# A change to a kernel

A Trainium2 kernel in raw Bass. Each change is traced through the code before it is run; then its result is given, and at the end why.

## The inputs

The reference program's inputs, by name, type and shape:

~~~text
x: float32 [128, 128, 256]
adj: float32 [128, 128]
L0_gnn_b: float32 [128]
L1_gnn_w_qkv: float32 [256, 768]
L1_gnn_w_proj: float32 [256, 256]
L1_gnn_b_proj: float32 [256]
L1_gnn_ln_gamma: float32 [256]
L1_gnn_ln_beta: float32 [256]
~~~

## The kernel

This version passes the check below. Parts that the changes do not touch are left out, as marked.

~~~python
from contextlib import ExitStack
import numpy as np
import concourse.bass as bass
from concourse import mybir
B, N, D = 128, 128, 256
H, HD = 8, 32
G = 4
STEPS = B // G
P = 128
DC = D // P
HC = P // HD
UNITS = G * DC
WS = 16.0
MS = 32.0
MASKED = -1e30
SCALE = float(HD) ** -0.5 / (WS * WS)
EPS = 1e-5
SC_SLOTS = 4
ROW_TILES = 4
SLOTS = 3
SUM_SEL = 2.0 ** -8
ROW_SEL = 2.0 ** -8
OS = WS * ROW_SEL / SUM_SEL
PAIR = 2 * DC
ACT_CONST = 6
DVE_CONST = 18
def build(nc, x, adj, bias0, w_qkv, w_proj, b_proj, gamma, beta, out):
    F32, F16, BF16 = mybir.dt.float32, mybir.dt.float16, mybir.dt.bfloat16
    ALU, ACT, AX = mybir.AluOpType, mybir.ActivationFunctionType, mybir.AxisListType
    with ExitStack() as ctx:
        def sb(name, shape, dt=F32):
            return ctx.enter_context(nc.sbuf_tensor(name, shape, dt))
        def ps(name, shape, dt=F32):
            return ctx.enter_context(nc.psum_tensor(name, shape, dt))
        def sem(name):
            return ctx.enter_context(nc.semaphore(name))
        adj_sb = sb("adj_sb", [P, N])
        w_sb = sb("w_sb", [P, DC, 3 * D])
# ... lines 39 to 45 left out
        w_hi = sb("w_hi", [P, DC, 3 * D], F16)
        w_lo = sb("w_lo", [P, DC, 3 * D], F16)
        adjT_hi = sb("adjT_hi", [P, N], F16)
        adjT_lo = sb("adjT_lo", [P, N], F16)
        mask_n = sb("mask_n", [P, 2, N], BF16)
        ident_rep = sb("ident_rep", [P, ROW_TILES, ROW_TILES, HD], BF16)
# ... lines 52 to 54 left out
        bp_rows = sb("bp_rows", [P, D], F16)
        bias_ones = sb("bias_ones", [P, P], F16)
        identf = sb("identf", [P, P])
        identb = sb("identb", [P, P], BF16)
# ... lines 59 to 96 left out
        o_sb = sb("o_sb", [P, G, D])
# ... lines 98 to 104 left out
        sc_ps = [ps(f"sc_ps{i}", [P, HC, N]) for i in range(SC_SLOTS)]
        a_ps = [ps(f"a_ps{i}", [P, G * N]) for i in range(2)]
        sum_ps = ps("sum_ps", [P, 4, N])
        pv_ps = ps("pv_ps", [P, PAIR, N])
        o_ps = sum_ps[:, 2:4].rearrange("p c n -> p (c n)")
        core_load = sem("core_load")
        adj_load = sem("adj_load")
        c_load = sem("c_load")
        pool_const = sem("pool_const")
        act_const = sem("act_const")
        dve_const = sem("dve_const")
# ... lines 116 to 123 left out
        hT_in = sem("hT_in")
# ... lines 125 to 130 left out
        v_ready = sem("v_ready")
        qk_psum = sem("qk_psum")
# ... lines 133 to 152 left out
        o_ready = sem("o_ready")
# ... lines 154 to 161 left out
        mask_psum = sem("mask_psum")
        mask_ready = sem("mask_ready")
# ... lines 164 to 166 left out
        def wait(eng, s, value):
            if value > 0:
                eng.wait_ge(s, value)
        def pipeline(step):
            for t in range(STEPS + 2):
                step(t, t % SLOTS, t < STEPS, 1 <= t <= STEPS, t >= 2, t + 1 < STEPS, t + 2 < STEPS, t + 3 < STEPS)
        block = ctx.enter_context(nc.Block())
        @block.sync
        def _(sp):
# ... lines 176 to 182 left out
            def copy_x(t):
                wait(sp, copied, 16 * t)
                nc.sync.dma_start(out.rearrange("(g b) n d -> g (b n) d", b=G)[t],
                                  x.rearrange("(g b) n d -> g (b n) d", b=G)[t]).then_inc(copied, 16)
            def load_x(t, par):
                wait(sp, h_ready, G * (t - 2))
                sp.wait_ge(x_loaded, 16 * t)
                nc.sync.dma_start(x_sb[:, par], xg[t]).then_inc(x_loaded, 16)
            def first_transposes():
                for part, ready in enumerate((hhi_ready, hlo_ready)):
                    sp.wait_ge(ready, G)
                    nc.sync.dma_start_transpose(hT[:, 0, part].rearrange("p b c n -> p (b c) n"),
                                                h_parts[:, 0, part].rearrange("p b d -> p (b d)")).then_inc(
                                                    hT_in if part else hT_first, 16)
            def transpose_h(t, par):
                wait(sp, v_psum, 2 * (t - 2))
                sp.wait_ge(hhi_ready, G * (t + 1))
                sp.wait_ge(hlo_ready, G * (t + 1))
                nc.sync.dma_start_transpose(hT[:, par].rearrange("p a b c n -> p (a b c) n"),
                                            h_parts[:, par].rearrange("p a b d -> p (a b d)")).then_inc(hT_in, 16)
            ORDER = ("C0 T0 X0").split()
            def step(t, k, a, e, d, prep, norm, load):
                for what in ORDER:
                    kind, i = what[0], int(what[1])
                    if kind == "C" and a:
                        copy_x(t)
                    elif kind == "T" and prep:
                        transpose_h(t + 1, (k + 1) % SLOTS)
                    elif kind == "X" and load:
                        load_x(t + 3, k)
            load_x(1, 1)
            first_transposes()
            load_x(2, 2)
            pipeline(step)
        @block.tensor
        def _(pe):
            pe.wait_ge(adj_load, 16)
            pe.wait_ge(pool_const, 1)
            nc.tensor.transpose(sc_ps[0][:, 0, :], adj_sb[:], identf[:]).then_inc(adjT_ps, 1)
            pe.wait_ge(act_const, 2)
            pe.wait_ge(dve_const, 3)
            def layer0(t, par, i):
                pe.wait_ge(qkhi_ready, 4 * t + 3 + i)
                pe.wait_ge(qklo_ready, 4 * t + 3 + i)
# ... lines 227 to 266 left out
            def mask_scores(t, j, e):
                if e:
                    pe.wait_ge(p_ready, UNITS * (t - 1) + HC * (j + 1))
                elif j == 1:
                    pe.wait_ge(smax_ready, HC)
                put_mask(mask_q)
            def scores(t, j):
                pe.wait_ge(qkhi_ready, 4 * t + 2 * j + 2)
                pe.wait_ge(qklo_ready, 4 * t + 2 * j + 2)
# ... lines 276 to 282 left out
            def transpose_max(t):
                pe.wait_ge(smax_twice, t + 1)
                nc.tensor.transpose(sc_ps[0][:, 0, :], smax[:].rearrange("p i s j b -> p (i s j b)"),
                                    identf[:]).then_inc(maxT_psum, 1)
            def mask_scores_T(g, j, a):
# ... lines 288 to 291 left out
                else:
                    pe.wait_ge(p_ready, UNITS * g + HC)
                put_mask(mask_k)
            def scores_T(g, j):
                for b in range(G):
                    for k, q in ((qk_hi, qk_hi), (qk_hi, qk_lo), (qk_lo, qk_hi)):
                        for i in range(HC):
                            head = slice(HD * i, HD * (i + 1))
# ... lines 300 to 306 left out
            def values(g, par, u):
# ... lines 308 to 311 left out
                if u == 0:
                    pe.wait_ge(p_ready, UNITS * (g + 1))
                    wait(pe, oT_ready, 2 * g)
                    wait(pe, rsum_ready, g)
                    wait(pe, o_ready, G * g)
                for i in range(HC):
                    h = HC * j + i
                    nc.tensor.matmul(pv_ps[HD * i:HD * (i + 1), u % PAIR], v_sb[:, par, b, HD * h:HD * (h + 1)],
# ... lines 320 to 324 left out
            def spread(g, i):
# ... lines 326 to 330 left out
                for n in range(PAIR):
                    mm = nc.tensor.matmul(pv_ps[:, n], sel_row[:, PAIR * i + n].rearrange("p h d -> p (h d)"), rpair[:],
                                          start=True, stop=True)
                mm.then_inc(r_psum, 1)
            def project_o(g, b):
                pe.wait_ge(ohi_ready, 2 * g + b // 2 + 1)
                pe.wait_ge(olo_ready, G * g + b + 1)
                wait(pe, o_ready, G * g + b)
                if b == 0:
                    pe.wait_ge(rsum_ready, g + 1)
                if g == 0 and b == 0:
                    pe.wait_ge(act_const, ACT_CONST)
                    pe.wait_ge(dve_const, DVE_CONST)
                nc.tensor.matmul(o_ps, bias_ones[:], bp_rows[:], start=True, stop=False)
                for k, (o, w) in enumerate(((oT_hi, wp_hi), (oT_hi, wp_lo), (oT_lo, wp_hi))):
                    for j in range(DC):
                        mm = nc.tensor.matmul(o_ps, o[:, b, j], w[:, j], start=False, stop=(k == 2 and j == DC - 1))
                mm.then_inc(o_psum, 1)
            ORDER = ("Q0 Y0 Y1 Y2 Y3 N0 E0 Q1 R0 Q2 K0 S0 R1 O0 Q3 O1 L0 N1 E1 O2 L1 O3 K1 S1 V0 V1 P0 P1 P2 P3 M0").split()
            def step(t, k, a, e, d, prep, norm, load):
                if t == 0:
                    pe.wait_ge(pool_const, 2)
                    pe.wait_ge(act_const, 3)
                    pe.wait_ge(dve_const, 5)
                    for way in range(2):
                        for c in range(ROW_TILES):
                            mm = nc.tensor.matmul(sc_ps[1 + way][:, c], ident_rep[:, c].rearrange("p r k -> p (r k)"),
                                                  mask_n[:, way], start=True, stop=True)
                        mm.then_inc(mask_psum, 1)
                    pe.wait_ge(mask_ready, 2)
                if t == 1:
                    pe.wait_ge(pool_const, 6)
                    pe.wait_ge(act_const, 4)
                for what in ORDER:
                    kind, i = what[0], int(what[1])
                    if kind == "L" and a:
                        layer0(t, k, i)
                    elif kind == "Q" and a:
                        project_qk(t, k, i)
                    elif kind == "V" and a:
                        project_v(t, k, i)
                    elif kind == "K" and a:
                        mask_scores(t, i, e)
                    elif kind == "S" and a:
                        scores(t, i)
                    elif kind == "M" and a:
                        transpose_max(t)
                    elif kind == "N" and e:
                        mask_scores_T(t - 1, i, a)
                    elif kind == "E" and e:
                        scores_T(t - 1, i)
                    elif kind == "P" and e:
                        values(t - 1, (k + 2) % SLOTS, i)
                    elif kind == "Y" and d:
                        values(t - 2, (k + 1) % SLOTS, PAIR + i)
                    elif kind == "R" and d:
                        spread(t - 2, i)
                    elif kind == "O" and d:
                        project_o(t - 2, i)
            pipeline(step)
        @block.scalar
        def _(act):
            def mask_constants():
                act.wait_ge(pool_const, 2)
                nc.scalar.activation(ident_rep[:], identb[:].rearrange("p (c k) -> p c k", k=HD).unsqueeze(2).to_broadcast(
                    [P, ROW_TILES, ROW_TILES, HD]), ACT.Copy).then_inc(act_const, 1)
            def row_constants():
                act.wait_ge(dve_const, 8)
                nc.scalar.activation(ms_sel[:], ms_rows[:].unsqueeze(2).to_broadcast([P, UNITS, N]), ACT.Copy,
                                     scale=MS / ROW_SEL).then_inc(act_const, 1)
            def later_constants():
                nc.scalar.activation(wp_hi[:], wp_sb[:], ACT.Copy, scale=WS).then_inc(act_const, 1)
                nc.scalar.activation(bp_parts[:, 0], bproj_sb[:], ACT.Copy).then_inc(act_const, 1)
            def rectify(t, par, b):
                if b == 0:
                    act.wait_ge(norm1, 4 * (t + 1))
                    wait(act, hlo_ready, G * t)
                nc.scalar.activation(h_sb[:, b], x_sb[:, par, b], ACT.Relu, bias=shift1[:, par, b:b + 1],
                                     scale=rstd1[:, par, b:b + 1]).then_inc(h_ready, 1)
            def h_high(t, par, b):
                act.wait_ge(h_ready, G * t + b + 1)
                if b == 0:
                    wait(act, a_psum, 2 * (t - 2))
                    wait(act, hT_in, 16 * (t - 2))
                nc.scalar.activation(h_parts[:, par, 0, b], h_sb[:, b], ACT.Copy).then_inc(hhi_ready, 1)
            def take_masks():
                for way, to in enumerate((mask_q, mask_k)):
                    act.wait_ge(mask_psum, way + 1)
                    nc.scalar.activation(to[:], sc_ps[1 + way][:], ACT.Copy).then_inc(mask_ready, 1)
            def layer0_numbers(t, par):
                act.wait_ge(amax_ready, 2 * (t + 1))
                wait(act, kept, t - 2)
                nc.scalar.activation(l0[:, par], amax[:], ACT.Relu, bias=bias0_sb[:, 0:1],
                                     scale=1.0 / WS).then_inc(l0_ready, 1)
            def take_v(t, par, i):
                act.wait_ge(v_psum, 2 * t + i + 1)
                nc.scalar.activation(v_sb[:, par, 2 * i:2 * i + 2].rearrange("p b d -> p (b d)"), a_ps[i][:],
                                     ACT.Copy).then_inc(v_ready, 1)
            def qk_high(t, c):
                act.wait_ge(qk_psum, 4 * t + c + 1)
                if c == 0:
                    wait(act, st_psum, DC * (t - 1))
                nc.scalar.activation(qk_hi[:, t % 2, c // 2, c % 2].rearrange("p b n -> p (b n)"), a_ps[c % 2][:],
                                     ACT.Copy).then_inc(qkhi_ready, 1)
            def max_high(t):
                act.wait_ge(maxT_psum, t + 1)
                wait(act, clo_ready, t)
                nc.scalar.activation(cpart[:], sc_ps[0][:, 0, :], ACT.Copy, scale=max_flag[:, 0:1]).then_inc(chi_ready, 1)
            def exps(g, u):
                j, i = u // HC, u % HC
                act.wait_ge(st_psum, DC * g + j + 1)
                if u == 0:
                    wait(act, pv_psum, UNITS * g)
                nc.scalar.activation(p_sb[:, j, i], sc_ps[i][:], ACT.Exp, scale=SCALE).then_inc(p_ready, 1)
            def take_pv(g, i):
                act.wait_ge(pv_psum, UNITS * g + PAIR * (i + 1))
                if i == 0:
                    wait(act, oT_ready, 2 * g)
                nc.scalar.activation(pv_sb[:, 2 * i:2 * i + 2].rearrange("p b c n -> p (b c) n"), pv_ps[:],
                                     ACT.Copy).then_inc(pv_ready, 1)
            def o_high(g, i):
                act.wait_ge(oT_ready, 2 * g + i + 1)
                if i == 0:
                    wait(act, o_psum, G * g)
                nc.scalar.activation(oT_hi[:, 2 * i:2 * i + 2], oT[:, 2 * i:2 * i + 2], ACT.Copy).then_inc(ohi_ready, 1)
            def take_o(g, b):
                act.wait_ge(o_psum, G * g + b + 1)
                if b == 0:
                    wait(act, tw_ready, G * g)
                nc.scalar.activation(o_sb[:, b], o_ps, ACT.Copy, scale=1.0 / (OS * WS)).then_inc(o_ready, 1)
            ORDER = ("Y0 Q0 E0 E1 E2 Q1 E3 C0 Q2 R0 R1 R2 O0 C1 R3 H0 Q3 H1 H2 H3 O1 E4 E5 O2 E6 E7 O3 V0 L0 A0 M0 V1").split()
            def step(t, k, a, e, d, prep, norm, load):
                if t == 1:
                    row_constants()
                    later_constants()
                for what in ORDER:
                    kind, i = what[0], int(what[1])
                    if kind == "L" and a:
                        layer0_numbers(t, k)
                    elif kind == "Q" and a:
                        qk_high(t, i)
                    elif kind == "V" and a:
                        take_v(t, k, i)
                    elif kind == "M" and a:
                        max_high(t)
                    elif kind == "E" and e:
                        exps(t - 1, i)
                    elif kind == "A" and e:
                        take_pv(t - 1, 0)
                    elif kind == "Y" and d:
                        take_pv(t - 2, 1)
                    elif kind == "O" and d:
                        take_o(t - 2, i)
                    elif kind == "C" and d:
                        o_high(t - 2, i)
                    elif kind == "R" and prep:
                        rectify(t + 1, (k + 1) % SLOTS, i)
                    elif kind == "H" and prep:
                        h_high(t + 1, (k + 1) % SLOTS, i)
            act.wait_ge(adjT_ps, 1)
            nc.scalar.activation(adjT_hi[:], sc_ps[0][:, 0, :], ACT.Copy, scale=WS).then_inc(act_const, 1)
            act.wait_ge(core_load, 16)
            nc.scalar.activation(w_hi[:], w_sb[:], ACT.Copy, scale=WS).then_inc(act_const, 1)
            for b in range(G):
                rectify(0, 0, b)
            for b in range(G):
                h_high(0, 0, b)
            mask_constants()
            take_masks()
            act.wait_ge(c_load, 16 * 5)
            pipeline(step)
        @block.vector
        def _(dve):
            nc.vector.memset(mhalf[:], -0.5).then_inc(dve_const, 1)
            def stats_x(t, par):
                dve.wait_ge(x_loaded, 16 * (t + 1))
                wait(dve, mv1_ready, G * t)
                for b in range(G):
                    nc.vector.bn_stats(st1[:, b], x_sb[:, par, b]).then_inc(stats1, 1)
            def aggregate_x(t):
                dve.wait_ge(stats1, G * (t + 1))
                wait(dve, norm1, 4 * t)
                for b in range(G):
                    nc.vector.bn_aggr(mv1[:, b], st1[:, b]).then_inc(mv1_ready, 1)
            def layer0_max(t, i):
                dve.wait_ge(a_psum, 2 * t + i + 1)
                if i == 0:
                    wait(dve, l0_ready, t)
                nc.vector.tensor_reduce(amax[:, 2 * i:2 * i + 2], a_ps[i][:].rearrange("p (b d) -> p b d", b=2), AX.X,
                                        ALU.max).then_inc(amax_ready, 1)
# ... lines 521 to 536 left out
            def repeat_max(t):
                dve.wait_ge(smax_ready, UNITS * (t + 1))
                nc.vector.tensor_copy(smax[:, :, 1], smax[:, :, 0]).then_inc(smax_twice, 1)
            def max_low(t):
                dve.wait_ge(chi_ready, t + 1)
                wait(dve, st_psum, DC * t)
                nc.vector.scalar_tensor_tensor(crow[:], sc_ps[0][:, 0, :], -1.0 / MS, cpart[:], ALU.mult,
                                               ALU.subtract).then_inc(clo_ready, 1)
# ... lines 545 to 565 left out
            def stats_o(g, b):
                dve.wait_ge(o_ready, G * g + b + 1)
                nc.vector.bn_stats(st2[:, b], o_sb[:, b]).then_inc(stats2, 1)
            def aggregate_o(g):
                dve.wait_ge(stats2, G * (g + 1))
                wait(dve, norm2, 4 * g)
                wait(dve, tw_ready, G * g)
                for b in range(G):
                    nc.vector.bn_aggr(mv2[:, b], st2[:, b]).then_inc(mv2_ready, 1)
            def finish(g, i):
                for b in (i // 2 * 2, i // 2 * 2 + 1):
# ... lines 577 to 582 left out
                    else:
# ... lines 584 to 586 left out
                        nc.vector.scalar_tensor_tensor(y_sb[:, b], t_sb[:, b], base2[:, b:b + 1], beta_sb[:],
                                                       ALU.add, ALU.add).then_inc(y_ready, 1)
            ORDER = ("I0 I1 Q0 I2 O0 Q1 Q2 O1 S0 S1 S2 S3 Q3 B0 X0 B1 B2 L0 B3 L1 G0 S4 S5 S6 S7 F0 U0 F1 F2 F3 X1 M0").split()
            def step(t, k, a, e, d, prep, norm, load):
                if t == 0:
                    row_constants()
                if t == 2:
                    later_constants()
                for what in ORDER:
                    kind, i = what[0], int(what[1])
                    if kind == "I" and d:
                        invert_sums(t - 2, i)
                    elif kind == "O" and d:
                        scale_o(t - 2, i)
                    elif kind == "B" and d:
                        stats_o(t - 2, i)
                    elif kind == "G" and d:
                        aggregate_o(t - 2)
                    elif kind == "F" and d:
                        finish(t - 2, i)
                    elif kind == "S" and a:
                        row_max(t, i)
                    elif kind == "U" and a:
                        repeat_max(t)
                    elif kind == "M" and a:
                        max_low(t)
                    elif kind == "L" and a:
                        layer0_max(t, i)
                    elif kind == "Q" and a:
                        qk_low(t, i)
                    elif kind == "X" and norm:
                        if i == 0:
                            stats_x(t + 2, (k + 2) % SLOTS)
                        else:
                            aggregate_x(t + 2)
            def split_core():
                dve.wait_ge(adjT_ps, 1)
                dve.wait_ge(act_const, 1)
                nc.vector.scalar_tensor_tensor(adjT_lo[:], sc_ps[0][:, 0, :], WS, adjT_hi[:], ALU.mult,
                                               ALU.subtract).then_inc(dve_const, 1)
                dve.wait_ge(core_load, 16)
                dve.wait_ge(act_const, 2)
                nc.vector.scalar_tensor_tensor(w_lo[:], w_sb[:], WS, w_hi[:], ALU.mult,
                                               ALU.subtract).then_inc(dve_const, 1)
            def mask_constants():
                nc.vector.tensor_scalar(mask_n[:, 0], adj_sb[:], 0.0, MASKED, ALU.is_equal, ALU.mult).then_inc(dve_const, 1)
                nc.vector.tensor_scalar(mask_n[:, 1], sc_ps[0][:, 0, :], 0.0, MASKED, ALU.is_equal,
                                        ALU.mult).then_inc(dve_const, 1)
            def row_constants():
                dve.wait_ge(pool_const, 6)
                nc.vector.tensor_reduce(lo_rows[:], lo_pick[:].rearrange("p h u -> p (h u)"), AX.X,
                                        ALU.add).then_inc(dve_const, 1)
                dve.wait_ge(dve_const, 6)
                nc.vector.tensor_scalar(max_flag[:], lo_rows[:], 1.0 / MS, 0.0, ALU.mult, ALU.add).then_inc(dve_const, 1)
                nc.vector.tensor_reduce(ms_rows[:], sel_row[:, :, :, 0], AX.X, ALU.add).then_inc(dve_const, 1)
            def later_constants():
                nc.vector.memset(bias_ones[:], OS * WS).then_inc(dve_const, 1)
                nc.vector.memset(bp_rows[:], 0.0).then_inc(dve_const, 1)
                dve.wait_ge(c_load, 16 * 5)
                dve.wait_ge(act_const, 5)
                nc.vector.scalar_tensor_tensor(wp_lo[:], wp_sb[:], WS, wp_hi[:], ALU.mult,
                                               ALU.subtract).then_inc(dve_const, 1)
                dve.wait_ge(act_const, 6)
                nc.vector.tensor_tensor(bproj_r1[:], bproj_sb[:], bp_parts[:, 0], ALU.subtract).then_inc(dve_const, 1)
                dve.wait_ge(dve_const, DVE_CONST - 6)
                nc.vector.tensor_copy(bp_parts[:, 1], bproj_r1[:]).then_inc(dve_const, 1)
                dve.wait_ge(dve_const, DVE_CONST - 5)
                nc.vector.tensor_tensor(bproj_r2[:], bproj_r1[:], bp_parts[:, 1], ALU.subtract).then_inc(dve_const, 1)
                dve.wait_ge(dve_const, DVE_CONST - 4)
                nc.vector.tensor_copy(bp_parts[:, 2], bproj_r2[:]).then_inc(dve_const, 1)
                dve.wait_ge(dve_const, DVE_CONST - 3)
                for i in range(3):
                    nc.vector.tensor_copy(bp_rows[HD * i:HD * i + 1], bp_parts[HD * i:HD * i + 1, i]).then_inc(dve_const, 1)
            stats_x(0, 0)
            aggregate_x(0)
            split_core()
            mask_constants()
            stats_x(1, 1)
            aggregate_x(1)
            pipeline(step)
        @block.gpsimd
        def _(pool):
            for i, m in enumerate((identf, identb)):
# ... lines 670 to 689 left out
            def o_low(g, b):
                pool.wait_ge(ohi_ready, 2 * g + b // 2 + 1)
                if b == 0:
                    wait(pool, o_psum, G * g)
                nc.gpsimd.tensor_tensor(oT_lo[:, b], oT[:, b], oT_hi[:, b], ALU.subtract).then_inc(olo_ready, 1)
# ... lines 695 to 704 left out
            def keep_l0(g, par):
                pool.wait_ge(l0_ready, g + 1)
                wait(pool, norm2, 4 * g)
                nc.gpsimd.tensor_scalar(l0_kept[:], l0[:, par], 1.0, 0.0, ALU.mult, ALU.add).then_inc(kept, 1)
            def widen(g, b):
                if b == 0:
                    pool.wait_ge(norm2, 4 * (g + 1))
                nc.gpsimd.tensor_scalar(w2_sb[:, b], gamma_sb[:], rstd2[:, b:b + 1], 1.0,
                                        ALU.mult, ALU.add).then_inc(w2_ready, 1)
            def store(g):
                pool.wait_ge(copied, 16 * (g + 1))
                pool.wait_ge(y_ready, G * (g + 1))
                nc.gpsimd.dma_start(og[g], y_sb[:], accum_op=ALU.add).then_inc(stored, 16)
            def later_constants():
# ... lines 719 to 726 left out
                for part in range(2):
                    nc.gpsimd.affine_select(out=sel_row[:], in_=sel_row[:], compare_op=ALU.not_equal, fill=ROW_SEL,
                                            base=-UNITS * part, pattern=[[-1, UNITS], [-HD, HC], [0, HD]],
                                            channel_multiplier=1).then_inc(pool_const, 1)
                    pool.wait_ge(pool_const, 4 + part)
                nc.gpsimd.affine_select(out=lo_pick[:], in_=lo_pick[:], compare_op=ALU.not_equal, fill=-1.0, base=-UNITS,
                                        pattern=[[-HD, HC], [-1, UNITS]], channel_multiplier=1).then_inc(pool_const, 1)
            ORDER = ("C0 C1 C2 C3 H0 H1 H2 H3 N0 W0 W1 W2 K0 W3 D0 X0").split()
            def step(t, k, a, e, d, prep, norm, load):
                if t == 1:
                    pool.wait_ge(c_load, 16 * 5)
                for what in ORDER:
                    kind, i = what[0], int(what[1])
                    if kind == "C" and d:
                        o_low(t - 2, i)
                    elif kind == "X" and norm:
                        invert_std_x(t + 2, (k + 2) % SLOTS)
                    elif kind == "H" and prep:
                        h_low(t + 1, (k + 1) % SLOTS, i)
                    elif kind == "N" and d:
                        normalise_o(t - 2)
                    elif kind == "K" and e:
                        keep_l0(t - 1, (k + 2) % SLOTS)
                    elif kind == "W" and d:
                        widen(t - 2, i)
                    elif kind == "D" and d:
                        store(t - 2)
            pool.wait_ge(dve_const, 1)
            invert_std_x(0, 0)
            for b in range(G):
                h_low(0, 0, b)
            invert_std_x(1, 1)
            later_constants()
            pipeline(step)
            pool.wait_ge(stored, 16 * STEPS)
_INS = ["x", "adj", "L0_gnn_b", "L1_gnn_w_qkv", "L1_gnn_w_proj", "L1_gnn_b_proj", "L1_gnn_ln_gamma", "L1_gnn_ln_beta"]
def kernel(**inputs):
# ... lines 764 to 767 left out
    for name in _INS:
        a = np.ascontiguousarray(inputs[name])
        arrays[f"in_{name}"] = a
        args.append(nc.dram_tensor(f"in_{name}", a.shape, mybir.dt.from_np(a.dtype), kind="ExternalInput").ap())
    out = nc.dram_tensor("out", (B, N, D), mybir.dt.float32, kind="ExternalOutput").ap()
# ... lines 773 to 776 left out
~~~

## The check

Each version is built for the chip and then run in the instruction-level simulator with its race detector on. The run must end, and the outputs must be finite and agree with the reference within bounds. A version can fail by a data race, a semaphore race, a deadlock, NaN or inf, wrong values, a read of memory that it has not written, or a refusal by the build. The simulator fills memory that was never written with NaN and refuses most reads of bytes that still belong to an earlier tile.

## Change 1, to the kernel above

~~~diff
--- before.py
+++ after.py
@@ -22,8 +22,9 @@
 ROW_SEL = 2.0 ** -8
 OS = WS * ROW_SEL / SUM_SEL
 PAIR = 2 * DC
-ACT_CONST = 6
-DVE_CONST = 18
+AWAKE = 26
+ACT_CONST = 5
+DVE_CONST = 19
 def build(nc, x, adj, bias0, w_qkv, w_proj, b_proj, gamma, beta, out):
     F32, F16, BF16 = mybir.dt.float32, mybir.dt.float16, mybir.dt.bfloat16
     ALU, ACT, AX = mybir.AluOpType, mybir.ActivationFunctionType, mybir.AxisListType
@@ -106,7 +107,8 @@
         a_ps = [ps(f"a_ps{i}", [P, G * N]) for i in range(2)]
         sum_ps = ps("sum_ps", [P, 4, N])
         pv_ps = ps("pv_ps", [P, PAIR, N])
-        o_ps = sum_ps[:, 2:4].rearrange("p c n -> p (c n)")
+        def o_ps(g, b):
+            return a_ps[b % 2][:, D:] if g == STEPS - 1 else sum_ps[:, 2:4].rearrange("p c n -> p (c n)")
         core_load = sem("core_load")
         adj_load = sem("adj_load")
         c_load = sem("c_load")
@@ -167,9 +169,15 @@
         def wait(eng, s, value):
             if value > 0:
                 eng.wait_ge(s, value)
-        def pipeline(step):
-            for t in range(STEPS + 2):
-                step(t, t % SLOTS, t < STEPS, 1 <= t <= STEPS, t >= 2, t + 1 < STEPS, t + 2 < STEPS, t + 3 < STEPS)
+        def phases(t):
+            return t % SLOTS, t < STEPS, 1 <= t <= STEPS, 2 <= t < STEPS + 2, t + 1 < STEPS, t + 2 < STEPS, t + 3 < STEPS
+        def pipeline(step, first, order, last):
+            for t in range(STEPS):
+                for what in (first if t == 0 else order):
+                    step(t, what[0], int(what[1]), *phases(t))
+            for what in last:
+                t = STEPS + len(what) - 2
+                step(t, what[0], int(what[1]), *phases(t))
         block = ctx.enter_context(nc.Block())
         @block.sync
         def _(sp):
@@ -201,26 +209,36 @@
                 nc.sync.dma_start_transpose(hT[:, par].rearrange("p a b c n -> p (a b c) n"),
                                             h_parts[:, par].rearrange("p a b d -> p (a b d)")).then_inc(hT_in, 16)
             ORDER = ("C0 T0 X0").split()
-            def step(t, k, a, e, d, prep, norm, load):
-                for what in ORDER:
-                    kind, i = what[0], int(what[1])
-                    if kind == "C" and a:
-                        copy_x(t)
-                    elif kind == "T" and prep:
-                        transpose_h(t + 1, (k + 1) % SLOTS)
-                    elif kind == "X" and load:
-                        load_x(t + 3, k)
+            FIRST = ("T0 X0 C0").split()
+            LAST = ()
+            def step(t, kind, i, k, a, e, d, prep, norm, load):
+                if kind == "C" and a:
+                    copy_x(t)
+                elif kind == "T" and prep:
+                    transpose_h(t + 1, (k + 1) % SLOTS)
+                elif kind == "X" and load:
+                    load_x(t + 3, k)
             load_x(1, 1)
             first_transposes()
             load_x(2, 2)
-            pipeline(step)
+            pipeline(step, FIRST, ORDER, LAST)
         @block.tensor
         def _(pe):
             pe.wait_ge(adj_load, 16)
             pe.wait_ge(pool_const, 1)
             nc.tensor.transpose(sc_ps[0][:, 0, :], adj_sb[:], identf[:]).then_inc(adjT_ps, 1)
+            pe.wait_ge(pool_const, 2)
             pe.wait_ge(act_const, 2)
-            pe.wait_ge(dve_const, 3)
+            pe.wait_ge(dve_const, 4)
+            for way in range(2):
+                for c in range(ROW_TILES):
+                    mm = nc.tensor.matmul(sc_ps[1 + way][:, c], ident_rep[:, c].rearrange("p r k -> p (r k)"),
+                                          mask_n[:, way], start=True, stop=True)
+                mm.then_inc(mask_psum, 1)
+            for _ in range(AWAKE):
+                nc.tensor.matmul(sc_ps[3][:], identb[:], identb[:].unsqueeze(1).to_broadcast([P, HC, P]),
+                                 start=True, stop=True)
+            pe.wait_ge(dve_const, 6)
             def layer0(t, par, i):
                 pe.wait_ge(qkhi_ready, 4 * t + 3 + i)
                 pe.wait_ge(qklo_ready, 4 * t + 3 + i)
@@ -269,6 +287,8 @@
                     pe.wait_ge(p_ready, UNITS * (t - 1) + HC * (j + 1))
                 elif j == 1:
                     pe.wait_ge(smax_ready, HC)
+                else:
+                    pe.wait_ge(mask_ready, 2)
                 put_mask(mask_q)
             def scores(t, j):
                 pe.wait_ge(qkhi_ready, 4 * t + 2 * j + 2)
@@ -293,6 +313,9 @@
                     pe.wait_ge(p_ready, UNITS * g + HC)
                 put_mask(mask_k)
             def scores_T(g, j):
+                if g == 0 and j == 0:
+                    pe.wait_ge(pool_const, 6)
+                    pe.wait_ge(act_const, 3)
                 for b in range(G):
                     for k, q in ((qk_hi, qk_hi), (qk_hi, qk_lo), (qk_lo, qk_hi)):
                         for i in range(HC):
@@ -313,7 +336,6 @@
                     pe.wait_ge(p_ready, UNITS * (g + 1))
                     wait(pe, oT_ready, 2 * g)
                     wait(pe, rsum_ready, g)
-                    wait(pe, o_ready, G * g)
                 for i in range(HC):
                     h = HC * j + i
                     nc.tensor.matmul(pv_ps[HD * i:HD * (i + 1), u % PAIR], v_sb[:, par, b, HD * h:HD * (h + 1)],
@@ -335,59 +357,52 @@
             def project_o(g, b):
                 pe.wait_ge(ohi_ready, 2 * g + b // 2 + 1)
                 pe.wait_ge(olo_ready, G * g + b + 1)
-                wait(pe, o_ready, G * g + b)
+                if g < STEPS - 1:
+                    wait(pe, o_ready, G * g + b)
+                elif b < 2:
+                    pe.wait_ge(v_ready, 2 * STEPS)
+                else:
+                    pe.wait_ge(o_ready, G * g + b - 1)
                 if b == 0:
                     pe.wait_ge(rsum_ready, g + 1)
                 if g == 0 and b == 0:
                     pe.wait_ge(act_const, ACT_CONST)
                     pe.wait_ge(dve_const, DVE_CONST)
-                nc.tensor.matmul(o_ps, bias_ones[:], bp_rows[:], start=True, stop=False)
+                nc.tensor.matmul(o_ps(g, b), bias_ones[:], bp_rows[:], start=True, stop=False)
                 for k, (o, w) in enumerate(((oT_hi, wp_hi), (oT_hi, wp_lo), (oT_lo, wp_hi))):
                     for j in range(DC):
-                        mm = nc.tensor.matmul(o_ps, o[:, b, j], w[:, j], start=False, stop=(k == 2 and j == DC - 1))
+                        mm = nc.tensor.matmul(o_ps(g, b), o[:, b, j], w[:, j], start=False, stop=(k == 2 and j == DC - 1))
                 mm.then_inc(o_psum, 1)
             ORDER = ("Q0 Y0 Y1 Y2 Y3 N0 E0 Q1 R0 Q2 K0 S0 R1 O0 Q3 O1 L0 N1 E1 O2 L1 O3 K1 S1 V0 V1 P0 P1 P2 P3 M0").split()
-            def step(t, k, a, e, d, prep, norm, load):
-                if t == 0:
-                    pe.wait_ge(pool_const, 2)
-                    pe.wait_ge(act_const, 3)
-                    pe.wait_ge(dve_const, 5)
-                    for way in range(2):
-                        for c in range(ROW_TILES):
-                            mm = nc.tensor.matmul(sc_ps[1 + way][:, c], ident_rep[:, c].rearrange("p r k -> p (r k)"),
-                                                  mask_n[:, way], start=True, stop=True)
-                        mm.then_inc(mask_psum, 1)
-                    pe.wait_ge(mask_ready, 2)
-                if t == 1:
-                    pe.wait_ge(pool_const, 6)
-                    pe.wait_ge(act_const, 4)
-                for what in ORDER:
-                    kind, i = what[0], int(what[1])
-                    if kind == "L" and a:
-                        layer0(t, k, i)
-                    elif kind == "Q" and a:
-                        project_qk(t, k, i)
-                    elif kind == "V" and a:
-                        project_v(t, k, i)
-                    elif kind == "K" and a:
-                        mask_scores(t, i, e)
-                    elif kind == "S" and a:
-                        scores(t, i)
-                    elif kind == "M" and a:
-                        transpose_max(t)
-                    elif kind == "N" and e:
-                        mask_scores_T(t - 1, i, a)
-                    elif kind == "E" and e:
-                        scores_T(t - 1, i)
-                    elif kind == "P" and e:
-                        values(t - 1, (k + 2) % SLOTS, i)
-                    elif kind == "Y" and d:
-                        values(t - 2, (k + 1) % SLOTS, PAIR + i)
-                    elif kind == "R" and d:
-                        spread(t - 2, i)
-                    elif kind == "O" and d:
-                        project_o(t - 2, i)
-            pipeline(step)
+            FIRST = ("Q0 Q1 Q2 K0 S0 Q3 L0 L1 K1 S1 V0 V1 M0").split()
+            LAST = ("N0 E0 Y0 Y1 Y2 Y3 N1 E1 R0 R1 O0 O1 P0 P1 P2 P3 O2 O3 Y0+ Y1+ Y2+ Y3+ R0+ R1+ O0+ O1+ O2+ "
+                    "O3+").split()
+            def step(t, kind, i, k, a, e, d, prep, norm, load):
+                if kind == "L" and a:
+                    layer0(t, k, i)
+                elif kind == "Q" and a:
+                    project_qk(t, k, i)
+                elif kind == "V" and a:
+                    project_v(t, k, i)
+                elif kind == "K" and a:
+                    mask_scores(t, i, e)
+                elif kind == "S" and a:
+                    scores(t, i)
+                elif kind == "M" and a:
+                    transpose_max(t)
+                elif kind == "N" and e:
+                    mask_scores_T(t - 1, i, a)
+                elif kind == "E" and e:
+                    scores_T(t - 1, i)
+                elif kind == "P" and e:
+                    values(t - 1, (k + 2) % SLOTS, i)
+                elif kind == "Y" and d:
+                    values(t - 2, (k + 1) % SLOTS, PAIR + i)
+                elif kind == "R" and d:
+                    spread(t - 2, i)
+                elif kind == "O" and d:
+                    project_o(t - 2, i)
+            pipeline(step, FIRST, ORDER, LAST)
         @block.scalar
         def _(act):
             def mask_constants():
@@ -395,7 +410,7 @@
                 nc.scalar.activation(ident_rep[:], identb[:].rearrange("p (c k) -> p c k", k=HD).unsqueeze(2).to_broadcast(
                     [P, ROW_TILES, ROW_TILES, HD]), ACT.Copy).then_inc(act_const, 1)
             def row_constants():
-                act.wait_ge(dve_const, 8)
+                act.wait_ge(dve_const, 9)
                 nc.scalar.activation(ms_sel[:], ms_rows[:].unsqueeze(2).to_broadcast([P, UNITS, N]), ACT.Copy,
                                      scale=MS / ROW_SEL).then_inc(act_const, 1)
             def later_constants():
@@ -419,6 +434,8 @@
                     nc.scalar.activation(to[:], sc_ps[1 + way][:], ACT.Copy).then_inc(mask_ready, 1)
             def layer0_numbers(t, par):
                 act.wait_ge(amax_ready, 2 * (t + 1))
+                if t == 0:
+                    act.wait_ge(c_load, 16 * 5)
                 wait(act, kept, t - 2)
                 nc.scalar.activation(l0[:, par], amax[:], ACT.Relu, bias=bias0_sb[:, 0:1],
                                      scale=1.0 / WS).then_inc(l0_ready, 1)
@@ -457,48 +474,47 @@
                 act.wait_ge(o_psum, G * g + b + 1)
                 if b == 0:
                     wait(act, tw_ready, G * g)
-                nc.scalar.activation(o_sb[:, b], o_ps, ACT.Copy, scale=1.0 / (OS * WS)).then_inc(o_ready, 1)
+                nc.scalar.activation(o_sb[:, b], o_ps(g, b), ACT.Copy, scale=1.0 / (OS * WS)).then_inc(o_ready, 1)
             ORDER = ("Y0 Q0 E0 E1 E2 Q1 E3 C0 Q2 R0 R1 R2 O0 C1 R3 H0 Q3 H1 H2 H3 O1 E4 E5 O2 E6 E7 O3 V0 L0 A0 M0 V1").split()
-            def step(t, k, a, e, d, prep, norm, load):
-                if t == 1:
+            FIRST = ("R0 R1 H0 R2 H1 R3 H2 H3 Q0 Q1 Q2 Q3 V0 M0 L0 V1 Z0 Z1").split()
+            LAST = ("E0 E1 E2 E3 Y0 E4 E5 E6 E7 C0 C1 O0 O1 A0 O2 O3 Y0+ C0+ C1+ O0+ O1+ O2+ O3+").split()
+            def step(t, kind, i, k, a, e, d, prep, norm, load):
+                if kind == "L" and a:
+                    layer0_numbers(t, k)
+                elif kind == "Q" and a:
+                    qk_high(t, i)
+                elif kind == "V" and a:
+                    take_v(t, k, i)
+                elif kind == "M" and a:
+                    max_high(t)
+                elif kind == "E" and e:
+                    exps(t - 1, i)
+                elif kind == "A" and e:
+                    take_pv(t - 1, 0)
+                elif kind == "Y" and d:
+                    take_pv(t - 2, 1)
+                elif kind == "O" and d:
+                    take_o(t - 2, i)
+                elif kind == "C" and d:
+                    o_high(t - 2, i)
+                elif kind == "R" and prep:
+                    rectify(t + 1, (k + 1) % SLOTS, i)
+                elif kind == "H" and prep:
+                    h_high(t + 1, (k + 1) % SLOTS, i)
+                elif kind == "Z" and i == 0:
                     row_constants()
+                elif kind == "Z":
                     later_constants()
-                for what in ORDER:
-                    kind, i = what[0], int(what[1])
-                    if kind == "L" and a:
-                        layer0_numbers(t, k)
-                    elif kind == "Q" and a:
-                        qk_high(t, i)
-                    elif kind == "V" and a:
-                        take_v(t, k, i)
-                    elif kind == "M" and a:
-                        max_high(t)
-                    elif kind == "E" and e:
-                        exps(t - 1, i)
-                    elif kind == "A" and e:
-                        take_pv(t - 1, 0)
-                    elif kind == "Y" and d:
-                        take_pv(t - 2, 1)
-                    elif kind == "O" and d:
-                        take_o(t - 2, i)
-                    elif kind == "C" and d:
-                        o_high(t - 2, i)
-                    elif kind == "R" and prep:
-                        rectify(t + 1, (k + 1) % SLOTS, i)
-                    elif kind == "H" and prep:
-                        h_high(t + 1, (k + 1) % SLOTS, i)
             act.wait_ge(adjT_ps, 1)
             nc.scalar.activation(adjT_hi[:], sc_ps[0][:, 0, :], ACT.Copy, scale=WS).then_inc(act_const, 1)
-            act.wait_ge(core_load, 16)
-            nc.scalar.activation(w_hi[:], w_sb[:], ACT.Copy, scale=WS).then_inc(act_const, 1)
+            mask_constants()
             for b in range(G):
                 rectify(0, 0, b)
-            for b in range(G):
-                h_high(0, 0, b)
-            mask_constants()
+                if b > 0:
+                    h_high(0, 0, b - 1)
+            h_high(0, 0, G - 1)
             take_masks()
-            act.wait_ge(c_load, 16 * 5)
-            pipeline(step)
+            pipeline(step, FIRST, ORDER, LAST)
         @block.vector
         def _(dve):
             nc.vector.memset(mhalf[:], -0.5).then_inc(dve_const, 1)
@@ -587,66 +603,68 @@
                         nc.vector.scalar_tensor_tensor(y_sb[:, b], t_sb[:, b], base2[:, b:b + 1], beta_sb[:],
                                                        ALU.add, ALU.add).then_inc(y_ready, 1)
             ORDER = ("I0 I1 Q0 I2 O0 Q1 Q2 O1 S0 S1 S2 S3 Q3 B0 X0 B1 B2 L0 B3 L1 G0 S4 S5 S6 S7 F0 U0 F1 F2 F3 X1 M0").split()
-            def step(t, k, a, e, d, prep, norm, load):
-                if t == 0:
+            FIRST = ("Q0 Q1 Q2 S0 S1 Q3 S2 S3 L0 Z0 S4 S5 S6 S7 U0 M0 L1 X0 X1 Z1").split()
+            LAST = ("I0 I1 I2 O0 O1 B0 B1 B2 B3 G0 I0+ I1+ I2+ O0+ O1+ F0 F1 F2 F3 B0+ B1+ B2+ B3+ G0+ F0+ F1+ "
+                    "F2+ F3+").split()
+            def step(t, kind, i, k, a, e, d, prep, norm, load):
+                if kind == "I" and d:
+                    invert_sums(t - 2, i)
+                elif kind == "O" and d:
+                    scale_o(t - 2, i)
+                elif kind == "B" and d:
+                    stats_o(t - 2, i)
+                elif kind == "G" and d:
+                    aggregate_o(t - 2)
+                elif kind == "F" and d:
+                    finish(t - 2, i)
+                elif kind == "S" and a:
+                    row_max(t, i)
+                elif kind == "U" and a:
+                    repeat_max(t)
+                elif kind == "M" and a:
+                    max_low(t)
+                elif kind == "L" and a:
+                    layer0_max(t, i)
+                elif kind == "Q" and a:
+                    qk_low(t, i)
+                elif kind == "X" and norm:
+                    if i == 0:
+                        stats_x(t + 2, (k + 2) % SLOTS)
+                    else:
+                        aggregate_x(t + 2)
+                elif kind == "Z" and i == 0:
                     row_constants()
-                if t == 2:
+                elif kind == "Z":
                     later_constants()
-                for what in ORDER:
-                    kind, i = what[0], int(what[1])
-                    if kind == "I" and d:
-                        invert_sums(t - 2, i)
-                    elif kind == "O" and d:
-                        scale_o(t - 2, i)
-                    elif kind == "B" and d:
-                        stats_o(t - 2, i)
-                    elif kind == "G" and d:
-                        aggregate_o(t - 2)
-                    elif kind == "F" and d:
-                        finish(t - 2, i)
-                    elif kind == "S" and a:
-                        row_max(t, i)
-                    elif kind == "U" and a:
-                        repeat_max(t)
-                    elif kind == "M" and a:
-                        max_low(t)
-                    elif kind == "L" and a:
-                        layer0_max(t, i)
-                    elif kind == "Q" and a:
-                        qk_low(t, i)
-                    elif kind == "X" and norm:
-                        if i == 0:
-                            stats_x(t + 2, (k + 2) % SLOTS)
-                        else:
-                            aggregate_x(t + 2)
-            def split_core():
+            def mask_constants():
                 dve.wait_ge(adjT_ps, 1)
                 dve.wait_ge(act_const, 1)
                 nc.vector.scalar_tensor_tensor(adjT_lo[:], sc_ps[0][:, 0, :], WS, adjT_hi[:], ALU.mult,
                                                ALU.subtract).then_inc(dve_const, 1)
-                dve.wait_ge(core_load, 16)
-                dve.wait_ge(act_const, 2)
-                nc.vector.scalar_tensor_tensor(w_lo[:], w_sb[:], WS, w_hi[:], ALU.mult,
-                                               ALU.subtract).then_inc(dve_const, 1)
-            def mask_constants():
                 nc.vector.tensor_scalar(mask_n[:, 0], adj_sb[:], 0.0, MASKED, ALU.is_equal, ALU.mult).then_inc(dve_const, 1)
                 nc.vector.tensor_scalar(mask_n[:, 1], sc_ps[0][:, 0, :], 0.0, MASKED, ALU.is_equal,
                                         ALU.mult).then_inc(dve_const, 1)
+            def split_core():
+                dve.wait_ge(core_load, 16)
+                nc.vector.tensor_scalar(w_hi[:], w_sb[:], WS, 0.0, ALU.mult, ALU.add).then_inc(dve_const, 1)
+                dve.wait_ge(dve_const, 5)
+                nc.vector.scalar_tensor_tensor(w_lo[:], w_sb[:], WS, w_hi[:], ALU.mult,
+                                               ALU.subtract).then_inc(dve_const, 1)
             def row_constants():
                 dve.wait_ge(pool_const, 6)
                 nc.vector.tensor_reduce(lo_rows[:], lo_pick[:].rearrange("p h u -> p (h u)"), AX.X,
                                         ALU.add).then_inc(dve_const, 1)
-                dve.wait_ge(dve_const, 6)
+                dve.wait_ge(dve_const, 7)
                 nc.vector.tensor_scalar(max_flag[:], lo_rows[:], 1.0 / MS, 0.0, ALU.mult, ALU.add).then_inc(dve_const, 1)
                 nc.vector.tensor_reduce(ms_rows[:], sel_row[:, :, :, 0], AX.X, ALU.add).then_inc(dve_const, 1)
             def later_constants():
                 nc.vector.memset(bias_ones[:], OS * WS).then_inc(dve_const, 1)
                 nc.vector.memset(bp_rows[:], 0.0).then_inc(dve_const, 1)
                 dve.wait_ge(c_load, 16 * 5)
-                dve.wait_ge(act_const, 5)
+                dve.wait_ge(act_const, 4)
                 nc.vector.scalar_tensor_tensor(wp_lo[:], wp_sb[:], WS, wp_hi[:], ALU.mult,
                                                ALU.subtract).then_inc(dve_const, 1)
-                dve.wait_ge(act_const, 6)
+                dve.wait_ge(act_const, 5)
                 nc.vector.tensor_tensor(bproj_r1[:], bproj_sb[:], bp_parts[:, 0], ALU.subtract).then_inc(dve_const, 1)
                 dve.wait_ge(dve_const, DVE_CONST - 6)
                 nc.vector.tensor_copy(bp_parts[:, 1], bproj_r1[:]).then_inc(dve_const, 1)
@@ -659,11 +677,11 @@
                     nc.vector.tensor_copy(bp_rows[HD * i:HD * i + 1], bp_parts[HD * i:HD * i + 1, i]).then_inc(dve_const, 1)
             stats_x(0, 0)
             aggregate_x(0)
+            mask_constants()
             split_core()
-            mask_constants()
             stats_x(1, 1)
             aggregate_x(1)
-            pipeline(step)
+            pipeline(step, FIRST, ORDER, LAST)
         @block.gpsimd
         def _(pool):
             for i, m in enumerate((identf, identb)):
@@ -709,6 +727,8 @@
             def widen(g, b):
                 if b == 0:
                     pool.wait_ge(norm2, 4 * (g + 1))
+                if g == 0 and b == 0:
+                    pool.wait_ge(c_load, 16 * 5)
                 nc.gpsimd.tensor_scalar(w2_sb[:, b], gamma_sb[:], rstd2[:, b:b + 1], 1.0,
                                         ALU.mult, ALU.add).then_inc(w2_ready, 1)
             def store(g):
@@ -732,32 +752,31 @@
                 nc.gpsimd.affine_select(out=lo_pick[:], in_=lo_pick[:], compare_op=ALU.not_equal, fill=-1.0, base=-UNITS,
                                         pattern=[[-HD, HC], [-1, UNITS]], channel_multiplier=1).then_inc(pool_const, 1)
             ORDER = ("C0 C1 C2 C3 H0 H1 H2 H3 N0 W0 W1 W2 K0 W3 D0 X0").split()
-            def step(t, k, a, e, d, prep, norm, load):
-                if t == 1:
-                    pool.wait_ge(c_load, 16 * 5)
-                for what in ORDER:
-                    kind, i = what[0], int(what[1])
-                    if kind == "C" and d:
-                        o_low(t - 2, i)
-                    elif kind == "X" and norm:
-                        invert_std_x(t + 2, (k + 2) % SLOTS)
-                    elif kind == "H" and prep:
-                        h_low(t + 1, (k + 1) % SLOTS, i)
-                    elif kind == "N" and d:
-                        normalise_o(t - 2)
-                    elif kind == "K" and e:
-                        keep_l0(t - 1, (k + 2) % SLOTS)
-                    elif kind == "W" and d:
-                        widen(t - 2, i)
-                    elif kind == "D" and d:
-                        store(t - 2)
+            FIRST = ("H0 H1 H2 H3 Z0 X0 ").split()
+            LAST = ("C0 C1 C2 C3 N0 W0 W1 W2 W3 K0 D0 C0+ C1+ C2+ C3+ N0+ W0+ W1+ W2+ W3+ D0+").split()
+            def step(t, kind, i, k, a, e, d, prep, norm, load):
+                if kind == "C" and d:
+                    o_low(t - 2, i)
+                elif kind == "X" and norm:
+                    invert_std_x(t + 2, (k + 2) % SLOTS)
+                elif kind == "H" and prep:
+                    h_low(t + 1, (k + 1) % SLOTS, i)
+                elif kind == "Z":
+                    later_constants()
+                elif kind == "N" and d:
+                    normalise_o(t - 2)
+                elif kind == "K" and e:
+                    keep_l0(t - 1, (k + 2) % SLOTS)
+                elif kind == "W" and d:
+                    widen(t - 2, i)
+                elif kind == "D" and d:
+                    store(t - 2)
             pool.wait_ge(dve_const, 1)
             invert_std_x(0, 0)
             for b in range(G):
                 h_low(0, 0, b)
             invert_std_x(1, 1)
-            later_constants()
-            pipeline(step)
+            pipeline(step, FIRST, ORDER, LAST)
             pool.wait_ge(stored, 16 * STEPS)
 _INS = ["x", "adj", "L0_gnn_b", "L1_gnn_w_qkv", "L1_gnn_w_proj", "L1_gnn_b_proj", "L1_gnn_ln_gamma", "L1_gnn_ln_beta"]
 def kernel(**inputs):
~~~

### Trace

1. Hunks in order.
 - Constants: `AWAKE = 26`, `ACT_CONST` 6 to 5, `DVE_CONST` 18 to 19.
 - `o_ps` becomes a function: the upper half of `a_ps[b % 2]` for the last group, `sum_ps[:, 2:4]` otherwise.
 - `pipeline` takes `FIRST`, `ORDER` and `LAST` lists; a "+" token runs with t = STEPS + 1.
 - SP: `C0` moves last in the first trip; `LAST` is empty.
 - PE: mask matmuls move forward, then 26 dummy matmuls into `sc_ps[3]`; waits on `mask_ready`, `pool_const` and `act_const` move; `values` loses its `o_ready` wait; `project_o` gets new waits; new `FIRST` and `LAST`.
 - ACT: `w_hi` leaves, `mask_constants` moves up, `c_load` moves into `layer0_numbers`; new lists.
 - DVE: `w_hi` is made here, masks come before the weight split; new lists with Z0 and Z1.
 - Pool: `c_load` moves to `widen`, `later_constants` to Z0; new lists.

2. Constant counts. On ACT: `adjT_hi` 1, `ident_rep` 2, `ms_sel` 3, `wp_hi` 4, `bp_parts[:, 0]` 5. PE's wait for 2 covers `ident_rep`, the wait for 3 in `scores_T` covers `ms_sel`, and DVE's waits 4 and 5 cover `wp_hi` and `bp_parts`. On DVE: `mhalf` 1, `adjT_lo` 2, `mask_n` 3 and 4, `w_hi` 5, `w_lo` 6, `lo_rows` 7, `max_flag` 8, `ms_rows` 9, `bias_ones` 10, `bp_rows` cleared 11, `wp_lo` 12, `bproj_r1` 13, `bp_parts[:, 1]` 14, `bproj_r2` 15, `bp_parts[:, 2]` 16, the row copies 17 to 19. `DVE_CONST - 6` is 13, and the later offsets give 14, 15 and 16. All agree.

3. Mask start. PE waits `act_const` 2, `dve_const` 4 and `pool_const` 2, then writes `sc_ps[1]` and `sc_ps[2]`. ACT reads each after `mask_psum` 1 or 2. Could the first scores overwrite them too soon? For t = 0, j = 0, the added `pe.wait_ge(mask_ready, 2)` stands before `put_mask`. The project steps Q0 to Q2 before it feed `a_ps`, as `qk_high` reads there. Closed.

4. Dummy matmuls. Output `sc_ps[3]` is [128, 4, 128] fp32, 2 KiB, one bank. Moving data is `identb` broadcast to 512 columns, and `identb` was waited for. The bank is not used by the mask matmuls or the adjacency transpose. The Trainium skill's PSUM page states that matmuls complete in program order, so the later PE use of this bank is ordered after them. No fault.

5. `w_hi` on DVE: a `tensor_scalar` from fp32 SBUF to fp16 SBUF, legal, with `dve.wait_ge(dve_const, 5)` before `w_lo` reads it. PE waits `dve_const` 6 before its first weight use. Closed.

6. Last group's `o_ps`. `a_ps[b % 2][:, D:]` is 256 fp32 columns, as wide as before. b = 0 and 1 wait `v_ready` 2 * STEPS = 64, which is after ACT has read both `a_ps` tiles for the last group. b = 2 waits `o_ready` 4g + 1, meaning b = 0 has been read; b = 3 waits 4g + 2. `values` for g + 1 dropped `o_ready`; it writes `pv_ps`, a different bank from `o_ps`. The separate bank question of `sum_ps` partly depends on unseen lines of `values`.

7. First trip, engine by engine, since the order now differs from `ORDER`.
 PE: `Q0 Q1 Q2 K0 S0 Q3 L0 L1 K1 S1 V0 V1 M0`.
 ACT: `R0 R1 H0 R2 H1 R3 H2 H3 Q0 Q1 Q2 Q3 V0 M0 L0 V1 Z0 Z1`.
 DVE: `Q0 Q1 Q2 S0 S1 Q3 S2 S3 L0 Z0 S4 S5 S6 S7 U0 M0 L1 X0 X1 Z1`.
 In the steady DVE list L1 stands before S4 and M0 is last; here M0 stands before L1. Does anything that M0 needs depend on L1?

8. Chain of DVE M0 at t = 0. `max_low` begins `dve.wait_ge(chi_ready, t + 1)`, so 1. That increment comes only from `max_high`, which begins `act.wait_ge(maxT_psum, t + 1)`. That comes from `transpose_max`, PE's M0, whose own wait is `smax_twice` 1, given by DVE U0. U0 precedes M0, so this wait is met. But PE's M0 stands after V0 and V1 in PE's list, so V1 must get past its waits first.

9. What V1 must be ordered after. `layer0_max` for i = 1 reads `a_ps[1]` after `a_psum` 2 and increments `amax_ready` to 2. `take_v` for i = 1 reads `a_ps[1]` after `v_psum` 2, so V1 writes `a_ps[1]`, the very tile L1 reads. The body of `project_v` is left out, so its wait is not shown. Still, V1 can begin safely only once DVE's L1 has read `a_ps[1]`. In the passing code L1 and V1 are on different engines, and the printed PE waits before V1 (`qkhi_ready`, `qklo_ready`, `p_ready`, `smax_ready` at HC for t = 0) do not follow L1: in that DVE list S0 to S3 come before L1. The release must therefore sit in `project_v` itself or another unseen PE line before it, with `amax_ready` the semaphore L1 raises.

10. The cycle by hand. DVE halts at M0 on `chi_ready` = 0, with `amax_ready` at 1 from L0. ACT has done V0 at most and halts at M0 on `maxT_psum` = 0; its L0 and V1 are behind it. PE does V0 once `amax_ready` is 1 and stops at V1, which needs `amax_ready` 2. DVE L1, which would raise it, is behind DVE's M0. Thus DVE M0 needs ACT M0, ACT M0 needs PE M0, PE M0 is behind PE V1, and PE V1 needs DVE L1, which is behind DVE M0. If `project_v` asked for both layer0 halves at once, V0 would stop likewise.

11. Escape test. Could V1 be released through ACT instead? ACT's `layer0_numbers` waits `amax_ready` 2, and so lies on the same side. Could PE V1 go ahead with no release? Then it would overwrite `a_ps[1]` before L1 reads it on every schedule, since M0 must finish first; that would be wrong values instead of a stop. There is no order of these lists in which L1's read precedes V1's write. Steady trips keep L1 before M0 on DVE, so only the first trip suffers.

12. Remaining places. `bias0_sb` is covered by the `c_load` wait in ACT L0, which also precedes Z1's reads of `wp_sb` and `bproj_sb`. Pool's `later_constants` at Z0 waits on nothing printed from trip one of DVE M0, while DVE Z0 waits `pool_const` 6, which Pool reaches after its H tokens. `widen` for g = 0 waits `c_load` before `gamma_sb`. These close.

13. Weighing. The first-trip circle DVE M0, ACT M0, PE M0 behind V1, DVE L1 comes in group 0 and does not hinge on timing. The only other reading, an unreleased V1, would give wrong values and would contradict the passing version's need for that release. The forecast is a deadlock.

Verdict before the run: it deadlocks (chance of passing: 4 in 100).

### Result

The version failed with a semaphore race.

~~~text
SemaphoreRace: SP (I-70) increments semaphore 114:hT_in from 16 to 32 and is not ordered after PE (I-385)'s wait for it >= 16, which can be met by SP (I-65) (incremented it to 16) and also by this update: on hardware the wait may pass after either.
~~~

## Trying a fix

SP's I-70 raises hT_in from 16 to 32; PE's I-385 waits for 16, met by SP's I-65. These are likely `transpose_h(1)`, a first-trip wait in unprinted `project_qk`, and the low half of `first_transposes`. `transpose_h(1)` waits only for 8 on `hhi_ready` and `hlo_ready`. Formerly ACT's Q0, after PE's projection, preceded the H tokens. The new ACT `FIRST` puts R and H before Q0, so this order is lost. A repair must order each update after the previous transfer completes: SP waits for 16 * t, like `load_x`, and the prefetch stays early. The other printed load and copy counters are already chained. Separately, steps 7 to 10 trace a circle: DVE's M0 precedes L1, while PE's V1 overwrites `a_ps[1]` before PE's M0. L1 must precede M0.

~~~diff
--- before.py
+++ after.py
@@ -205,4 +205,5 @@
             def transpose_h(t, par):
                 wait(sp, v_psum, 2 * (t - 2))
+                sp.wait_ge(hT_in, 16 * t)
                 sp.wait_ge(hhi_ready, G * (t + 1))
                 sp.wait_ge(hlo_ready, G * (t + 1))
@@ -604,5 +605,5 @@
                                                        ALU.add, ALU.add).then_inc(y_ready, 1)
             ORDER = ("I0 I1 Q0 I2 O0 Q1 Q2 O1 S0 S1 S2 S3 Q3 B0 X0 B1 B2 L0 B3 L1 G0 S4 S5 S6 S7 F0 U0 F1 F2 F3 X1 M0").split()
-            FIRST = ("Q0 Q1 Q2 S0 S1 Q3 S2 S3 L0 Z0 S4 S5 S6 S7 U0 M0 L1 X0 X1 Z1").split()
+            FIRST = ("Q0 Q1 Q2 S0 S1 Q3 S2 S3 L0 Z0 S4 S5 S6 S7 U0 L1 M0 X0 X1 Z1").split()
             LAST = ("I0 I1 I2 O0 O1 B0 B1 B2 B3 G0 I0+ I1+ I2+ O0+ O1+ F0 F1 F2 F3 B0+ B1+ B2+ B3+ G0+ F0+ F1+ "
                     "F2+ F3+").split()
~~~

Before `transpose_h(t)`, exactly t increments of 16 are already issued, so the new SP wait can be met and orders the next update after them. L1 needs only PE's earlier L1 and frees V1, after which both M0 steps can run. The main remaining risk is the tail: O2 and O3 start groups in the bank of `sum_ps` between P3 and Y0+, which could disturb open sums, depending on left-out lines. Chance of passing: 66 in 100.

The patched version failed with a data race.

~~~text
PsumBankConflict: PSUM bank conflict (core 0): Activation READ(sum_ps) and the earlier PE WRITE(sum_ps) both use PSUM bank 6, partitions 0-31, and nothing orders them: the earlier instruction is PE instruction #14102 and engine Activation is only synchronized with PE instructions through #14097. Two engines may not access one 2048-byte PSUM bank within the same 32-partition quadrant at the same time, reads included and whether or not their bytes overlap (here partitions 0-31 on PE and 0-127 on Activation): the bank is one single-ported RAM per partition and the hardware does not arbitrate. On trn2 the NEFF runs to completion and NRT reports TRAINIUM_NC_ERROR_TYPE_PSUM_COLLISION (NRT_EXEC_COMPLETED_WITH_ERR, code 1004), a colliding read can return corrupted data and a colliding Activation or DVE write is mostly dropped; measured for every pairing of a PE write, an Activation read or write and a DVE read or write in one block, clean across quadrants and across banks. Order the two with a semaphore wait, or put them on different banks. (neuron-cc's scheduler fences such pairs, in a pass
~~~

### A second try, on top of the first

The hT_in race no longer shows; a hidden conflict now does. The message, cut at its end, says ACT reads `sum_ps` in bank 6 while PE's #14102 writes it, with ACT synchronized only through #14097. Five instructions likely span four value matmuls and the first sum, so the place is the tail. Change 1 dropped the `o_ready` wait from `values`. In a full trip V1 likely waits for DVE's L1, which follows B3 and thus `take_o`; the tail has no such chain. P0 directly follows O1, and Y0+ follows O3. Restoring G * g alone would deadlock, since O2 and O3 follow P0. A repair needs that wait, plus all four O before P0 on PE and before A0 on ACT. This also keeps O2's `start=True` outside the sums.

~~~diff
--- before.py
+++ after.py
@@ -338,4 +338,5 @@
                     wait(pe, oT_ready, 2 * g)
                     wait(pe, rsum_ready, g)
+                    wait(pe, o_ready, G * g)
                 for i in range(HC):
                     h = HC * j + i
@@ -377,5 +378,5 @@
             ORDER = ("Q0 Y0 Y1 Y2 Y3 N0 E0 Q1 R0 Q2 K0 S0 R1 O0 Q3 O1 L0 N1 E1 O2 L1 O3 K1 S1 V0 V1 P0 P1 P2 P3 M0").split()
             FIRST = ("Q0 Q1 Q2 K0 S0 Q3 L0 L1 K1 S1 V0 V1 M0").split()
-            LAST = ("N0 E0 Y0 Y1 Y2 Y3 N1 E1 R0 R1 O0 O1 P0 P1 P2 P3 O2 O3 Y0+ Y1+ Y2+ Y3+ R0+ R1+ O0+ O1+ O2+ "
+            LAST = ("N0 E0 Y0 Y1 Y2 Y3 N1 E1 R0 R1 O0 O1 O2 O3 P0 P1 P2 P3 Y0+ Y1+ Y2+ Y3+ R0+ R1+ O0+ O1+ O2+ "
                     "O3+").split()
             def step(t, kind, i, k, a, e, d, prep, norm, load):
@@ -479,5 +480,5 @@
             ORDER = ("Y0 Q0 E0 E1 E2 Q1 E3 C0 Q2 R0 R1 R2 O0 C1 R3 H0 Q3 H1 H2 H3 O1 E4 E5 O2 E6 E7 O3 V0 L0 A0 M0 V1").split()
             FIRST = ("R0 R1 H0 R2 H1 R3 H2 H3 Q0 Q1 Q2 Q3 V0 M0 L0 V1 Z0 Z1").split()
-            LAST = ("E0 E1 E2 E3 Y0 E4 E5 E6 E7 C0 C1 O0 O1 A0 O2 O3 Y0+ C0+ C1+ O0+ O1+ O2+ O3+").split()
+            LAST = ("E0 E1 E2 E3 Y0 E4 E5 E6 E7 C0 C1 O0 O1 O2 O3 A0 Y0+ C0+ C1+ O0+ O1+ O2+ O3+").split()
             def step(t, kind, i, k, a, e, d, prep, norm, load):
                 if kind == "L" and a:
~~~

In the tail `values(31, ...)` waits for `o_ready` 124, which ACT's O3 supplies before A0. PE's O2 and O3 need only ACT's C1, O1 and O2 and Pool's low parts, so no circle forms. Every later write to the sum bank follows all reads of `o_ps` there. What remains is the last group's use of `a_ps` and waits in left-out lines, which this run has not yet reached. Chance of passing: 84 in 100.

The patched version passed the check.

The run confirms that the patched version passes in the simulator; it was not run on a chip. No run tested the L1 move alone. The patch cures both shown faults, giving up O2 and O3 after P0 to P3. "A repair needs that wait, plus all four O" is too strong: group 30's `o_ps` could also move to `a_ps`, with its waits adapted. So is "A repair must order each update after the previous transfer completes": ordering it after PE's wait would also do. The place of PE's `hT_in` wait, the V1 chain, open sums and five-instruction reading are guesses at left-out lines.

## Why change 1 failed

For a wait for at least a count, an uncounted increment is safe when ordered after the wait or after the counted increments. In the first kernel `qk_high`'s wait for `qk_psum` gave the first order, if PE's wait for `hT_in` stands in the left-out lines of `project_qk`, before its increment.

The Trainium skill's DMA page gives the chip's side: with two DMAs in flight on one semaphore, the later one's early increments can fill the count, so PE could read `hT` before the first transfer has landed. Harm on a chip is possible, not run.

For the second fault, the skill's PSUM page keeps two engines off one bank and quadrant, even at disjoint columns. In the first kernel `ORDER` put O3 before P0, and `wait(pe, o_ready, G * g)` then held P0 until ACT had read every `o_ps` of the group before. The same page says that a first matmul clears the written-bits of its whole bank in the quadrants that it writes. If sums stay open from P3 to Y0+, O2 between them could lose partial sums.

The trace in hindsight. No step visited `hT_in`. Step 7 copied ACT's `R0 R1 H0 R2 H1 R3 H2 H3 Q0`, but asked only whether DVE's order could stall. That `H0` had followed `Q0` in `ORDER` was never weighed, nor which waits still held `transpose_h(1)` back. Both lists and `transpose_h` were printed; PE's wait for `hT_in` was not. Step 12's closing of the remaining places was too broad.

The circle of steps 8 to 11 may be real: it rests on a release of `a_ps[1]` in unprinted lines, and without one V1 would overwrite that tile before L1 reads it. The first run stopped at the race and the first try already moved L1, so no run confirms or refutes it; the patched version does not have it. Step 13 ranked it first without looking at the earlier projections.

Step 6 left open the bank question that the removed `wait(pe, o_ready, G * g)` raises, and step 13, with its "only other reading", dropped it. The second run bore it out: PE wrote `sum_ps` with nothing ordering that write and ACT's read. The new PE `LAST`, with P0 right after O1, was printed and called for that check in the tail.

To carry over. When a first-trip order moves a producer ahead of a consumer's step, check each DMA that the producer releases: if it adds to a semaphore whose lower count another engine still waits for, find what holds it until that wait has passed or until the counted increments have arrived. When a wait is removed, find what replaces it in the tail as well as in the full trips, and judge PSUM by bank and quadrant, not by columns.
